# A change to a kernel

A Trainium2 kernel in raw Bass. Each change is traced through the code before it is run; then its result is given, and at the end why.

## The inputs

From the reference program:

~~~python
kernel_name = 'mk_dlrm_tower_d1_rec_r8_f54a12'
~~~

The reference program's inputs, by name, type and shape:

~~~text
r_dense_t: float32 [2048, 256]
ids: int32 [2048, 26]
tbl_0: float32 [12500, 64]
tbl_1: float32 [125000, 64]
tbl_2: float32 [1000, 64]
tbl_3: float32 [1250, 64]
tbl_4: float32 [1000, 64]
tbl_5: float32 [1000, 64]
tbl_6: float32 [12500, 64]
tbl_7: float32 [12500, 64]
tbl_8: float32 [12500, 64]
tbl_9: float32 [1000, 64]
tbl_10: float32 [1250, 64]
tbl_11: float32 [1000, 64]
tbl_12: float32 [1000, 64]
tbl_13: float32 [1000, 64]
tbl_14: float32 [1250, 64]
tbl_15: float32 [12500, 64]
tbl_16: float32 [1000, 64]
tbl_17: float32 [12500, 64]
tbl_18: float32 [1250, 64]
tbl_19: float32 [125000, 64]
tbl_20: float32 [125000, 64]
tbl_21: float32 [1250, 64]
tbl_22: float32 [1000, 64]
tbl_23: float32 [1000, 64]
tbl_24: float32 [1250, 64]
tbl_25: float32 [1250, 64]
W_top1: float32 [768, 512]
b_top1: float32 [512]
W_top2: float32 [512, 256]
b_top2: float32 [256]
W_top3: float32 [256, 1]
L0_rec_Wd: float32 [128, 256]
L0_rec_gd: float32 [128]
L0_rec_bd: float32 [128]
L0_rec_Ws: float32 [128, 64]
L0_rec_gs: float32 [128]
L0_rec_bs: float32 [128]
L0_rec_Wsi: float32 [32, 26]
L0_rec_gsi: float32 [32]
L0_rec_bsi: float32 [32]
L0_rec_Wl: float32 [512, 528]
L0_rec_gl: float32 [512]
L0_rec_bl: float32 [512]
~~~

## The kernel

This version passes the check below.

~~~python
from contextlib import ExitStack
import concourse.bass as bass
from concourse import mybir
FP32 = mybir.dt.float32
INT32 = mybir.dt.int32
ALU = mybir.AluOpType
ACT = mybir.ActivationFunctionType
AXX = mybir.AxisListType.X
P = 128
NF, D = 26, 64
E = 128
NP = 32
DD = 256
MAXD, DIMS = 512, 384
H1, H2 = 512, 256
EPS = 1e-5
NQ = 4
NJ = P // NQ
GRAM = NP + 2
ND = NP // 2
PAIR = ND * NP
ROWS = PAIR + 2 * NP
RC = 5
ZB_PAIR = ND * NP
ZB_X = (NP + ND) * NP
BATCHES = [range(0, 4), range(4, 7), range(7, 10), range(10, 13)]
HALVES = [range(0, 14), range(14, 26)]
ACT_FEATURES = 12
ACT_PIECES = 4
GATE = (1, 3, 4, 4)
def tri(i, j):
    return i * (i - 1) // 2 + j
def after(engine, sem, value):
    if value > 0:
        engine.wait_ge(sem, value)
def window(x, first, *dims):
    return bass.AP(x[:, 0:1].tensor, first, [x[:, 0:1].ap[0]] + [list(d) for d in dims])
def tower(nc, a, out):
    T = a["ids"].shape[0] // P
    tables = [a[f"tbl_{f}"] for f in range(NF)]
    with ExitStack() as ctx:
        def sb(name, shape, dt=FP32):
            return ctx.enter_context(nc.sbuf_tensor(name, shape, dt))
        def bank(name, shape):
            return ctx.enter_context(nc.psum_tensor(name, shape, FP32))
        def sem(name):
            return ctx.enter_context(nc.semaphore(name))
        ws = sb("ws", [P, D]); wsi = sb("wsi", [NP, NF]); wd = sb("wd", [P, DD])
        gs = sb("gs", [P, 1]); bs = sb("bs", [P, 1]); gd = sb("gd", [P, 1]); bd = sb("bd", [P, 1])
        gsi = sb("gsi", [P, NP]); bsi = sb("bsi", [P, NP]); gl = sb("gl", [P, 3]); bl = sb("bl", [P, 3])
        w1 = sb("w1", [P, 5, H1]); w2 = sb("w2", [P, 4, H2]); w3 = sb("w3", [P, 2]); w3p = sb("w3p", [P, 2, P])
        b1 = sb("b1", [P, 4]); b2 = sb("b2", [P, 2])
        ident = sb("ident", [P, P]); center = sb("center", [P, P]); center_p = sb("center_p", [NP, NP])
        ones = sb("ones", [P, P]); eps = sb("eps", [P, 1])
        wsc = sb("wsc", [P, 2, D]); wsg = sb("wsg", [P, 2, D])
        gram_w = sb("gram_w", [P, P]); projw = sb("projw", [P, E]); mix = sb("mix", [P, NQ * NP])
        bias_y = sb("bias_y", [P, NP]); wdt = sb("wdt", [P, 2, E]); wlt = sb("wlt", [P, RC, MAXD])
        wsq = sb("wsq", [P, 4, ROWS]); wex = sb("wex", [P, 4, 2 * NP])
        twice = sb("twice", [P, 2, 2 * NP]); gain = sb("gain", [P, ROWS]); gain_t = sb("gain_t", [P, RC])
        u1 = sb("u1", [P, 4, NP + 1]); u2 = sb("u2", [P, 4, NP]); u3 = sb("u3", [P, 4, NP])
        wmean = sb("wmean", [P, RC]); b1p = sb("b1p", [P, 4])
        idx = sb("idx", [P, T, NF], INT32)
        emb = [sb(f"emb{h}", [P, NF, D]) for h in range(2)]
        nrm = sb("nrm", [P, D, NP])
        byn = [sb(f"byn{h}", [P, NJ, D]) for h in range(2)]
        embt = sb("embt", [P, 4, P]); prod = [sb(f"prod{h}", [P, 8, D]) for h in range(2)]
        var_n = sb("var_n", [P, NF]); var_m = sb("var_m", [P, NF]); std_n = sb("std_n", [P, NF]); rstd_n = sb("rstd_n", [P, NF])
        mixed = [sb(f"mixed{h}", [P, 512]) for h in range(2)]
        yb = [sb(f"yb{h}", [P, 2, 16, NP]) for h in range(2)]
        sq = sb("sq", [P, 2, 16, NP])
        var_y = [sb(f"var_y{h}", [P, 32]) for h in range(2)]
        std_y = [sb(f"std_y{h}", [P, 32]) for h in range(2)]
        rstd_y = [sb(f"rstd_y{h}", [P, 32]) for h in range(2)]
        V = [sb(f"V{h}", [P, 2, 4, 4, NQ, GRAM]) for h in range(2)]
        zs = [sb(f"zs{h}", [P, GRAM, NJ]) for h in range(2)]
        zb = sb("zb", [P, ZB_X + 2 * NP])
        zt = sb("zt", [P, RC, P])
        dense = [sb(f"dense{h}", [P, DD]) for h in range(2)]
        dt = [sb(f"dt{h}", [P, 2, P]) for h in range(5)]
        ss_x = sb("ss_x", [P, 1]); sd_x = sb("sd_x", [P, 1]); r_x = sb("r_x", [P, 1])
        xn = sb("xn", [P, E]); xt = [sb(f"xt{h}", [P, P]) for h in range(3)]
        ss_o = sb("ss_o", [P, 1]); sq_o = sb("sq_o", [P, MAXD]); sd_o = sb("sd_o", [P, 1]); r_o = sb("r_o", [P, 1])
        z = sb("z", [P, DIMS]); z_t = sb("z_t", [P, 3, P])
        h1 = sb("h1", [P, 4, P]); h2 = sb("h2", [P, 2, P]); y_sb = sb("y_sb", [1, T, P])
        scratch = V[1][:, :, :, :, :, :].rearrange("p a b c d e -> p (a b c d e)")
        wl = scratch[:, 0:4 * 528].rearrange("p (o r) -> p o r", o=4)
        wtmp = scratch[:, 4 * 528:4 * 528 + 2 * ND * 2 * NP].rearrange("p (o d c) -> p o d c", o=2, d=ND)
        b_a, b_mix, b_y, b_z = bank("b_a", [P, 512]), bank("b_mix", [P, 512]), bank("b_y", [P, 2, 512]), bank("b_z", [P, 512])
        b_x, b_l0, b_l1 = bank("b_x", [P, 512]), bank("b_l0", [P, 512]), bank("b_l1", [P, 512])
        b_l = [b_l0, b_l1]
        w_rec, w_x, w_mlp, w_wl = sem("w_rec"), sem("w_x"), sem("w_mlp"), sem("w_wl")
        ident_ready, center_ready, const_chain = sem("ident_ready"), sem("center_ready"), sem("const_chain")
        wsc_mm, mixw_mm, gramw_mm, projw_mm, biasy_mm, wdt_mm, b1p_mm, gain_mm, wlt_mm = (
            sem("wsc_mm"), sem("mixw_mm"), sem("gramw_mm"), sem("projw_mm"), sem("biasy_mm"), sem("wdt_mm"), sem("b1p_mm"),
            sem("gain_mm"), sem("wlt_mm"))
        wsc_ready, mixw_ready, gramw_ready, projw_ready, wdt_ready, mlp_ready, wsq_zero, wsq_act, wsq_ready, gain_ready, wlt_ready = (
            sem("wsc_ready"), sem("mixw_ready"), sem("gramw_ready"), sem("projw_ready"), sem("wdt_ready"), sem("mlp_ready"),
            sem("wsq_zero"), sem("wsq_act"), sem("wsq_ready"), sem("gain_ready"), sem("wlt_ready"))
        idx_loaded = [sem(f"idx_loaded{h}") for h in range(2)]
        gathered = [[sem(f"gathered{h}{b}") for b in range(4)] for h in range(2)]
        emb_transposed, embt_copied, gw_done = sem("emb_transposed"), sem("embt_copied"), sem("gw_done")
        prod_done, varn_done, varm_done, stdn_done, rstdn_done, nrm_ready, act_nrm, byn_ready = (
            sem("prod_done"), sem("varn_done"), sem("varm_done"), sem("stdn_done"), sem("rstdn_done"), sem("nrm_ready"), sem("act_nrm"), sem("byn_ready"))
        mix_done, mixed_copied, proj_done = sem("mix_done"), sem("mixed_copied"), sem("proj_done")
        y_biased, y_squared, vary_done, stdy_done, rstdy_done, y_scaled = (
            sem("y_biased"), sem("y_squared"), sem("vary_done"), sem("stdy_done"), sem("rstdy_done"), sem("y_scaled"))
        gram_done, zs_copied, zb_ready, zt_done, zt_copied = (
            sem("gram_done"), sem("zs_copied"), sem("zb_ready"), sem("zt_done"), sem("zt_copied"))
        dense_loaded = [sem(f"dense_loaded{h}") for h in range(2)]
        x_transposed, dt_copied, x_projected, x_step, x_std, x_rstd, xn_done, xt_done, x_copied = (
            sem("x_transposed"), sem("dt_copied"), sem("x_projected"), sem("x_step"), sem("x_std"), sem("x_rstd"), sem("xn_done"),
            sem("xt_done"), sem("x_copied"))
        o_done, o_step, o_std, o_rstd, z_ready, zz_done, zz_copied = (
            sem("o_done"), sem("o_step"), sem("o_std"), sem("o_rstd"), sem("z_ready"), sem("zz_done"), sem("zz_copied"))
        h1_done, h1_relued, h2_done, h2_relued, y_done, y_copied, out_stored = (
            sem("h1_done"), sem("h1_relued"), sem("h2_done"), sem("h2_relued"), sem("y_done"), sem("y_copied"), sem("out_stored"))
        N_REC, N_X, N_MLP, N_WL = 4, 3, 8, 3
        ids_v = a["ids"].rearrange("(t p) f -> p t f", p=P)
        dense_v = a["r_dense_t"].rearrange("(t p) f -> t p f", p=P)
        out_v = out.rearrange("(t p) d -> d t p", t=T)
        def column(x):
            return x.rearrange("(p o) -> p o", o=1)
        def features(b):
            return range(2 * BATCHES[b][0], 2 * BATCHES[b][-1] + 2)
        def real(t):
            return 0 <= t < T
        def wsq_copies(parity):
            for p in range(parity, NP, 2):
                row, far = tri(p + 1, 0), max(0, p - ND)
                yield wsq[:, :, PAIR + p:PAIR + p + 1], wl[:, :, row:row + 1]
                if far:
                    yield window(wsq, (NP - 1 - p) * NP + p, (ROWS, 4), (NP, far)), wl[:, :, row + 1:row + 1 + far]
                if p:
                    yield (window(wsq, (p - far - 1) * NP + far, (ROWS, 4), (1 - NP, p - far)),
                           wl[:, :, row + 1 + far:row + 1 + p])
        block = ctx.enter_context(nc.Block())
        @block.sync
        def _(sp):
            def load(dst, src, s, slow=False):
                sp.dma_start(dst, src, allow_slow_non_contiguous=slow).then_inc(s, 16)
            load(idx[:, 0:1, :], ids_v[:, 0:1, :], idx_loaded[0])
            load(ws[:, :], a["L0_rec_Ws"], w_rec)
            load(gs[:, :], column(a["L0_rec_gs"]), w_rec)
            load(wsi[:, :], a["L0_rec_Wsi"], w_rec)
            load(bs[:, :], column(a["L0_rec_bs"]), w_rec)
            load(wd[:, :], a["L0_rec_Wd"], w_x)
            load(dense[0][:, :], dense_v[0], dense_loaded[0])
            load(idx[:, 1:T, :], ids_v[:, 1:T, :], idx_loaded[1])
            load(gd[:, :], column(a["L0_rec_gd"]), w_x)
            load(bd[:, :], column(a["L0_rec_bd"]), w_x)
            load(dense[1][:, :], dense_v[1], dense_loaded[1])
            sp.wait_ge(w_wl, 16 * N_WL)
            load(b2[:, :], a["b_top2"].rearrange("(c p) -> p c", p=P), w_mlp, True)
            load(gl[:, :], a["L0_rec_gl"][0:DIMS].rearrange("(c p) -> p c", p=P), w_mlp, True)
            load(bl[:, :], a["L0_rec_bl"][0:DIMS].rearrange("(c p) -> p c", p=P), w_mlp, True)
            load(b1[:, :], a["b_top1"].rearrange("(c p) -> p c", p=P), w_mlp, True)
            load(w3[:, :], a["W_top3"].rearrange("(c p) o -> p (c o)", p=P), w_mlp, True)
            load(w1[:, 0:3, :], a["W_top1"][0:DIMS, :].rearrange("(c p) m -> p c m", p=P), w_mlp)
            load(w1[:, 3:5, :], a["W_top1"][MAXD:, :].rearrange("(c p) m -> p c m", p=P), w_mlp)
            load(w2[:, :, :], a["W_top2"].rearrange("(c p) m -> p c m", p=P), w_mlp)
            for u in range(T + 3):
                if u + 2 < T:
                    sp.wait_ge(x_transposed, u + 1)
                    sp.dma_start(dense[u % 2][:, :], dense_v[u + 2]).then_inc(dense_loaded[u % 2], 16)
                if real(u - 3):
                    sp.wait_ge(y_copied, u - 2)
                    sp.dma_start(out_v[:, u - 3, :], y_sb[:, u - 3, :]).then_inc(out_stored, 16)
            sp.wait_ge(out_stored, 16 * T)
        @block.gpsimd
        def _(pool):
            nc.gpsimd.memset(ident[:, :], 0.0).then_inc(ident_ready, 1)
            pool.wait_ge(ident_ready, 1)
            nc.gpsimd.affine_select(out=ident[:, :], in_=ident[:, :], compare_op=ALU.not_equal, fill=1.0, base=0,
                                    pattern=[[-1, P]], channel_multiplier=1).then_inc(ident_ready, 1)
            for t in range(T):
                if t < 2:
                    pool.wait_ge(idx_loaded[t], 16)
                for b in range(4):
                    after(pool, nrm_ready, 2 * (t - 2) + b // 2 + 1)
                    if b == 0:
                        after(pool, act_nrm, ACT_PIECES * (t - 1))
                    after(pool, gram_done, 4 * (t - 2) + GATE[b])
                    for f in features(b):
                        pool.indirect_dma_start(out=emb[t % 2][:, f, :], out_offset=None, in_=tables[f],
                                                in_offset=bass.IndirectOffsetOnAxis(ap=idx[:, t, f:f + 1], axis=0)
                                                ).then_inc(gathered[t % 2][b], 16)
        @block.tensor
        def _(pe):
            def prepare():
                pe.wait_ge(w_rec, 16 * N_REC)
                pe.wait_ge(center_ready, 1)
                nc.tensor.matmul(b_a[:, 0:D], center[:, :], ws[:, :], start=True, stop=True).then_inc(wsc_mm, 1)
                nc.tensor.matmul(b_x[0:NF, 0:NP], wsi[:, :], center_p[:, :], start=True, stop=True).then_inc(mixw_mm, 1)
                pe.wait_ge(wsc_ready, 1)
                both = wsc[:, :, :].rearrange("p a d -> p (a d)")
                nc.tensor.matmul(b_y[:, 0, 0:P], both, both, start=True, stop=True).then_inc(gramw_mm, 1)
                nc.tensor.transpose(b_y[:, 1, 0:E], wsg[:, :, :].rearrange("p a d -> p (a d)"), ident[:, :]).then_inc(projw_mm, 1)
                pe.wait_ge(mixw_ready, 1)
                nc.tensor.matmul(b_z[:, 0:NP], ones[0:NF, :], mix[0:NF, 0:NP], start=True, stop=True).then_inc(biasy_mm, 1)
                pe.wait_ge(w_x, 16 * N_X)
                for c in range(2):
                    last = nc.tensor.matmul(b_mix[:, c * E:(c + 1) * E], wd[:, c * P:(c + 1) * P], center[:, :], start=True, stop=True)
                last.then_inc(wdt_mm, 1)
            def prepare_b1():
                pe.wait_ge(w_mlp, 16 * N_MLP)
                for m in range(4):
                    for c in range(3):
                        last = nc.tensor.matmul(b_l0[:, m:m + 1], w1[:, c, m * P:(m + 1) * P], bl[:, c:c + 1],
                                                start=(c == 0), stop=(c == 2))
                last.then_inc(b1p_mm, 1)
            def prepare_gain():
                pe.wait_ge(wsq_ready, 1)
                for c in range(RC):
                    n = min(P, ROWS - c * P)
                    last = nc.tensor.matmul(b_l1[0:n, c:c + 1], gain[:, c * P:c * P + n], ident[:, 0:1], start=True, stop=True)
                last.then_inc(gain_mm, 1)
            def prepare_wlt(c):
                if c == 0:
                    pe.wait_ge(mlp_ready, 1)
                if c == 1:
                    pe.wait_ge(gain_ready, 1)
                after(pe, wlt_ready, c - 1)
                for oc in range(4):
                    o = slice(oc * P, (oc + 1) * P)
                    if c < RC - 1:
                        last = nc.tensor.transpose(b_l[c % 2][:, o], wsq[:, oc, c * P:(c + 1) * P], ident[:, :])
                    else:
                        nc.tensor.transpose(b_l[c % 2][0:64, o], wsq[:, oc, PAIR:ROWS], ident[:, :], tile_position=(0, 0))
                        last = nc.tensor.matmul(b_l[c % 2][64:128, o], wex[:, oc, :], ident[:, :], start=True, stop=True, tile_position=(0, 64))
                last.then_inc(wlt_mm, 1)
            def transposes(t, b):
                pe.wait_ge(gathered[t % 2][b], 16 * len(features(b)) * (t // 2 + 1))
                after(pe, prod_done, 4 * t + b)
                for n, c in enumerate(BATCHES[b]):
                    last = nc.tensor.transpose(b_a[:, n * P:(n + 1) * P], emb[t % 2][:, 2 * c:2 * c + 2, :].rearrange("p n d -> p (n d)"),
                                               ident[:, :])
                last.then_inc(emb_transposed, 1)
            def norms(t, b):
                if t == 0 and b == 0:
                    pe.wait_ge(gramw_ready, 1)
                pe.wait_ge(embt_copied, 4 * t + b + 1)
                for n, c in enumerate(BATCHES[b]):
                    last = nc.tensor.matmul(b_a[:, n * P:(n + 1) * P], embt[:, n, :], gram_w[:, :], start=True, stop=True)
                last.then_inc(gw_done, 1)
            def mix_features(t, c):
                if c == 0:
                    pe.wait_ge(byn_ready, 2 * (t + 1))
                after(pe, mixed_copied, 4 * t + c)
                for m in range(4):
                    j = 8 * c + 2 * m
                    last = nc.tensor.matmul(b_mix[:, m * P:(m + 1) * P], byn[t % 2][:, j:j + 2, :].rearrange("p j d -> p (j d)"),
                                            mix[:, :], start=True, stop=True)
                last.then_inc(mix_done, 1)
            def project(t, c):
                if t == 0 and c == 0:
                    pe.wait_ge(projw_ready, 2)
                pe.wait_ge(mixed_copied, 4 * t + c + 1)
                after(pe, y_biased, 4 * t + c)
                for j2 in range(2):
                    r = slice(64 * j2, 64 * j2 + 64)
                    last = nc.tensor.matmul(b_y[:, j2, :], projw[r, :], mixed[c % 2][r, :], start=True, stop=True,
                                            tile_position=(64 * j2, 0))
                last.then_inc(proj_done, 1)
            def gram(t, c):
                if c == 0:
                    pe.wait_ge(x_copied, 2 * (t + 1))
                pe.wait_ge(y_scaled, 4 * t + c + 1)
                after(pe, zs_copied, 4 * t + c)
                for j in range(8):
                    for q in range(NQ):
                        v = V[t % 2][:, j % 2, c, j // 2, q, :]
                        last = nc.tensor.matmul(b_z[32 * q:32 * q + 32, GRAM * j:GRAM * (j + 1)], v[:, 0:NP], v, start=True, stop=True)
                last.then_inc(gram_done, 1)
            def dense_transposes(t):
                pe.wait_ge(dense_loaded[t % 2], 16 * (t // 2 + 1))
                if t == 0:
                    pe.wait_ge(mixw_ready, 1)
                after(pe, x_copied, 2 * t)
                for f in range(2):
                    last = nc.tensor.transpose(b_x[:, f * P:(f + 1) * P], dense[t % 2][:, f * P:(f + 1) * P], ident[:, :])
                last.then_inc(x_transposed, 1)
            def dense_project(t):
                if t == 0:
                    pe.wait_ge(wdt_ready, 1)
                pe.wait_ge(dt_copied, t + 1)
                for f in range(2):
                    last = nc.tensor.matmul(b_x[:, 2 * P:3 * P], dt[t % 5][:, f, :], wdt[:, f, :], start=(f == 0), stop=(f == 1))
                last.then_inc(x_projected, 1)
            def dense_back(t):
                pe.wait_ge(xn_done, t + 1)
                nc.tensor.transpose(b_x[:, 3 * P:4 * P], xn[:, :], ident[:, :]).then_inc(xt_done, 1)
            def pair_rows(t):
                if t == 0:
                    pe.wait_ge(wlt_ready, RC)
                pe.wait_ge(zb_ready, 3 * (t + 1))
                after(pe, h1_relued, 4 * (t - 1) + 2)
                for c in range(4):
                    last = nc.tensor.transpose(b_l0[:, c * P:(c + 1) * P], zb[:, ZB_PAIR + c * P:ZB_PAIR + (c + 1) * P], ident[:, :])
                last.then_inc(zt_done, 1)
            def x_rows(t):
                pe.wait_ge(zt_copied, 2 * t + 1)
                nc.tensor.transpose(b_l0[0:64, 0:P], zb[:, ZB_X:ZB_X + 2 * NP], ident[:, :], tile_position=(0, 0))
                nc.tensor.matmul(b_l0[64:96, 0:P], ones[:, 0:32], xt[t % 3][:, :], start=True, stop=True, tile_position=(0, 64)).then_inc(zt_done, 1)
            def interact(t):
                pe.wait_ge(zt_copied, 2 * t + 1)
                after(pe, y_copied, t)
                for c in range(RC - 1):
                    nc.tensor.matmul(b_l1[:, :], zt[:, c, :], wlt[:, c, :], start=(c == 0), stop=False)
            def interact_x(t):
                pe.wait_ge(zt_copied, 2 * (t + 1))
                nc.tensor.matmul(b_l1[:, :], zt[:, RC - 1, :], wlt[:, RC - 1, :], start=False, stop=True).then_inc(o_done, 1)
            def interact_back(t):
                pe.wait_ge(z_ready, t + 1)
                for c in range(3):
                    last = nc.tensor.transpose(b_l0[:, c * P:(c + 1) * P], z[:, c * P:(c + 1) * P], ident[:, :])
                last.then_inc(zz_done, 1)
            def layer1(t, k):
                pe.wait_ge(zz_copied, t + 1)
                for m in (2 * k, 2 * k + 1):
                    dst = b_l[k][:, (m % 2) * P:(m % 2 + 1) * P]
                    for n, c in enumerate((3, 4, 0, 1, 2)):
                        rhs = dt[t % 5][:, c - 3, :] if c > 2 else z_t[:, c, :]
                        last = nc.tensor.matmul(dst, w1[:, c, m * P:(m + 1) * P], rhs, start=(n == 0), stop=(n == 4))
                last.then_inc(h1_done, 1)
            def layer2(t):
                pe.wait_ge(h1_relued, 4 * (t + 1))
                for m in range(2):
                    for c in range(4):
                        last = nc.tensor.matmul(b_l1[:, (m + 2) * P:(m + 3) * P], w2[:, c, m * P:(m + 1) * P], h1[:, c, :],
                                                start=(c == 0), stop=(c == 3))
                last.then_inc(h2_done, 1)
            def layer3(t):
                pe.wait_ge(h2_relued, 2 * (t + 1))
                for c in range(2):
                    last = nc.tensor.matmul(b_l1[:, 0:P], w3p[:, c, :], h2[:, c, :], start=(c == 0), stop=(c == 1))
                last.then_inc(y_done, 1)
            prepare()
            for u in range(T + 3):
                t0, t1, t2, t3 = u, u - 1, u - 2, u - 3
                if real(t0):
                    transposes(t0, 0)
                    norms(t0, 0)
                if real(t1):
                    mix_features(t1, 0)
                if real(t2):
                    gram(t2, 3)
                if real(t1):
                    project(t1, 0)
                    mix_features(t1, 1)
                if real(t3):
                    layer2(t3)
                if real(t0):
                    transposes(t0, 1)
                if real(t1):
                    mix_features(t1, 2)
                    project(t1, 1)
                if real(t2):
                    pair_rows(t2)
                if real(t0):
                    norms(t0, 1)
                if u == 0:
                    prepare_b1()
                    prepare_gain()
                    prepare_wlt(0)
                    prepare_wlt(1)
                    prepare_wlt(2)
                    prepare_wlt(3)
                    prepare_wlt(4)
                if real(t3):
                    layer3(t3)
                if real(t1):
                    dense_back(t1)
                if real(t2):
                    x_rows(t2)
                if real(t1):
                    project(t1, 2)
                if real(t2):
                    interact(t2)
                if real(t0):
                    transposes(t0, 2)
                if real(t1):
                    gram(t1, 0)
                if real(t2):
                    interact_x(t2)
                if real(t0):
                    norms(t0, 2)
                if real(t1):
                    mix_features(t1, 3)
                    project(t1, 3)
                if real(t0):
                    dense_transposes(t0)
                    transposes(t0, 3)
                if real(t2):
                    interact_back(t2)
                if real(t0):
                    norms(t0, 3)
                if real(t1):
                    gram(t1, 1)
                if real(t2):
                    layer1(t2, 0)
                if real(t1):
                    gram(t1, 2)
                if real(t0):
                    dense_project(t0)
                if real(t2):
                    layer1(t2, 1)
        @block.scalar
        def _(act):
            act.dma_start(wl[:, :, :], a["L0_rec_Wl"].rearrange("(c p) r -> p c r", p=P)).then_inc(w_wl, 16)
            act.dma_start(gsi[:, :], a["L0_rec_gsi"].rearrange("(o p) -> o p", o=1).broadcast_to([P, NP])).then_inc(w_wl, 16)
            act.dma_start(bsi[:, :], a["L0_rec_bsi"].rearrange("(o p) -> o p", o=1).broadcast_to([P, NP])).then_inc(w_wl, 16)
            def prepare_wsq():
                act.wait_ge(wsq_zero, 1)
                act.wait_ge(w_wl, 16 * N_WL)
                for dst, src in wsq_copies(1):
                    last = nc.scalar.activation(dst, src, ACT.Copy)
                last.then_inc(wsq_act, 1)
            def copy_embt(t, b):
                n = len(BATCHES[b])
                act.wait_ge(emb_transposed, 4 * t + b + 1)
                after(act, gw_done, 4 * t + b)
                nc.scalar.activation(embt[:, 0:n, :], b_a[:, 0:n * P].rearrange("p (c l) -> p c l", l=P), ACT.Copy).then_inc(embt_copied, 1)
            def deviation_n(t, k):
                f = HALVES[k]
                act.wait_ge(varm_done, 2 * t + k + 1)
                after(act, rstdn_done, 2 * (t - 1) + k + 1)
                nc.scalar.activation(std_n[:, f[0]:f[-1] + 1], var_m[:, f[0]:f[-1] + 1], ACT.Sqrt, bias=eps[:, 0:1]).then_inc(stdn_done, 1)
            def normalize(t, lo, hi):
                act.wait_ge(rstdn_done, 2 * t + 1)
                after(act, byn_ready, 2 * t)
                for f in range(lo, hi):
                    last = nc.scalar.activation(nrm[:, :, f], emb[t % 2][:, f, :], ACT.Copy, scale=rstd_n[:, f:f + 1])
                last.then_inc(act_nrm, 1)
            def copy_mixed(t, c):
                act.wait_ge(mix_done, 4 * t + c + 1)
                after(act, proj_done, 4 * t + c - 1)
                nc.scalar.activation(mixed[c % 2][:, :], b_mix[:, :], ACT.Copy).then_inc(mixed_copied, 1)
            def square_y(t, c):
                act.wait_ge(y_biased, 4 * t + c + 1)
                after(act, vary_done, 4 * t + c)
                nc.scalar.activation(sq[:, :, :, :], yb[c % 2][:, :, :, :], ACT.Square, scale=NP ** -0.5).then_inc(y_squared, 1)
            def deviation_y(t, c):
                act.wait_ge(vary_done, 4 * t + c + 1)
                after(act, rstdy_done, 4 * t + c - 1)
                nc.scalar.activation(std_y[c % 2][:, :], var_y[c % 2][:, :], ACT.Sqrt, bias=eps[:, 0:1]).then_inc(stdy_done, 1)
            def copy_zs(t, c):
                act.wait_ge(gram_done, 4 * t + c + 1)
                if c == 0:
                    after(act, zb_ready, 3 * (t - 1))
                nc.scalar.activation(zs[t % 2][:, :, 8 * c:8 * c + 8].rearrange("p c j -> p j c"),
                                     b_z[:, 0:8 * GRAM].rearrange("p (j c) -> p j c", c=GRAM), ACT.Copy).then_inc(zs_copied, 1)
            def copy_dt(t):
                act.wait_ge(x_transposed, t + 1)
                after(act, h1_done, 2 * (t - 4))
                nc.scalar.activation(dt[t % 5][:, :, :], b_x[:, 0:2 * P].rearrange("p (f b) -> p f b", f=2), ACT.Copy).then_inc(dt_copied, 1)
            def deviation_x(t):
                act.wait_ge(x_projected, t + 1)
                after(act, x_std, t)
                nc.scalar.activation(sq_o[:, 0:E], b_x[:, 2 * P:3 * P], ACT.Square, accum_out=ss_x[:, :]).then_inc(x_step, 1)
                act.wait_ge(x_step, t + 1)
                after(act, x_rstd, t)
                nc.scalar.activation(sd_x[:, :], ss_x[:, :], ACT.Sqrt, bias=eps[:, 0:1], scale=1.0 / E).then_inc(x_std, 1)
            def scale_x(t):
                act.wait_ge(x_rstd, t + 1)
                after(act, xt_done, t)
                nc.scalar.activation(xn[:, :], b_x[:, 2 * P:3 * P], ACT.Copy, scale=r_x[:, 0:1]).then_inc(xn_done, 1)
            def copy_x(t):
                act.wait_ge(xt_done, t + 1)
                after(act, gram_done, 4 * (t - 1))
                after(act, zt_done, 2 * (t - 2))
                if t == 1:
                    act.wait_ge(wsq_ready, 1)
                src = b_x[:, 3 * P:4 * P]
                nc.scalar.activation(V[t % 2][:, :, :, :, :, NP].rearrange("e h c m q -> e q (c m) h"),
                                     src.rearrange("e (q a h) -> e q a h", q=NQ, h=2), ACT.Identity, scale=gd[:, 0:1], bias=bd[:, 0:1]
                                     ).then_inc(x_copied, 1)
                nc.scalar.activation(xt[t % 3][:, :], src, ACT.Identity, scale=gd[:, 0:1], bias=bd[:, 0:1]).then_inc(x_copied, 1)
            def copy_pairs(t):
                act.wait_ge(zt_done, 2 * t + 1)
                after(act, o_done, t)
                nc.scalar.activation(zt[:, 0:4, :], b_l0[:, :].rearrange("p (c b) -> p c b", c=4), ACT.Copy).then_inc(zt_copied, 1)
            def copy_x_rows(t):
                act.wait_ge(zt_done, 2 * t + 2)
                nc.scalar.activation(zt[0:96, 4, :], b_l0[0:96, 0:P], ACT.Copy).then_inc(zt_copied, 1)
            def deviation_o(t):
                act.wait_ge(o_done, t + 1)
                after(act, o_std, t)
                nc.scalar.activation(sq_o[:, :], b_l1[:, :], ACT.Square, accum_out=ss_o[:, :]).then_inc(o_step, 1)
                act.wait_ge(o_step, t + 1)
                after(act, o_rstd, t)
                nc.scalar.activation(sd_o[:, :], ss_o[:, :], ACT.Sqrt, bias=eps[:, 0:1], scale=1.0 / MAXD).then_inc(o_std, 1)
            def scale_o(t):
                act.wait_ge(o_rstd, t + 1)
                after(act, zz_done, t)
                nc.scalar.activation(z[:, :], b_l1[:, 0:DIMS], ACT.Copy, scale=r_o[:, 0:1]).then_inc(z_ready, 1)
            def copy_z(t):
                act.wait_ge(zz_done, t + 1)
                after(act, h1_done, 2 * t)
                nc.scalar.activation(z_t[:, :, :], b_l0[:, 0:DIMS].rearrange("p (c b) -> p c b", c=3), ACT.Copy).then_inc(zz_copied, 1)
            def relu1(t, k):
                act.wait_ge(h1_done, 2 * t + k + 1)
                after(act, h2_done, t)
                for m in (2 * k, 2 * k + 1):
                    nc.scalar.activation(h1[:, m, :], b_l[k][:, (m % 2) * P:(m % 2 + 1) * P], ACT.Relu, bias=b1p[:, m:m + 1]).then_inc(h1_relued, 1)
            def relu2(t):
                act.wait_ge(h2_done, t + 1)
                after(act, y_done, t)
                for m in range(2):
                    nc.scalar.activation(h2[:, m, :], b_l1[:, (m + 2) * P:(m + 3) * P], ACT.Relu, bias=b2[:, m:m + 1]).then_inc(h2_relued, 1)
            def copy_y(t):
                act.wait_ge(y_done, t + 1)
                nc.scalar.activation(y_sb[:, t, :], b_l1[0:1, 0:P], ACT.Copy).then_inc(y_copied, 1)
            prepare_wsq()
            for u in range(T + 3):
                t0, t1, t2, t3 = u, u - 1, u - 2, u - 3
                if real(t0):
                    copy_embt(t0, 0)
                if real(t3):
                    relu1(t3, 1)
                if real(t1):
                    copy_mixed(t1, 0)
                if real(t2):
                    copy_zs(t2, 3)
                if real(t1):
                    copy_mixed(t1, 1)
                    square_y(t1, 0)
                if real(t3):
                    relu2(t3)
                if real(t0):
                    copy_embt(t0, 1)
                if real(t1):
                    scale_x(t1)
                    copy_mixed(t1, 2)
                    deviation_y(t1, 0)
                if real(t2):
                    copy_pairs(t2)
                if real(t1):
                    square_y(t1, 1)
                if real(t3):
                    copy_y(t3)
                if real(t1):
                    copy_x(t1)
                if real(t2):
                    copy_x_rows(t2)
                if real(t0):
                    copy_embt(t0, 2)
                if real(t1):
                    deviation_y(t1, 1)
                    square_y(t1, 2)
                if real(t0):
                    deviation_n(t0, 0)
                if real(t1):
                    copy_zs(t1, 0)
                if real(t2):
                    deviation_o(t2)
                if real(t1):
                    copy_mixed(t1, 3)
                    deviation_y(t1, 2)
                if real(t0):
                    normalize(t0, 0, 4)
                if real(t2):
                    scale_o(t2)
                if real(t0):
                    copy_embt(t0, 3)
                if real(t2):
                    copy_z(t2)
                if real(t1):
                    square_y(t1, 3)
                if real(t0):
                    normalize(t0, 4, 7)
                    normalize(t0, 7, 10)
                if real(t1):
                    copy_zs(t1, 1)
                if real(t0):
                    deviation_n(t0, 1)
                    normalize(t0, 10, 12)
                if real(t1):
                    deviation_y(t1, 3)
                if real(t0):
                    copy_dt(t0)
                if real(t2):
                    relu1(t2, 0)
                if real(t1):
                    copy_zs(t1, 2)
                if real(t0):
                    deviation_x(t0)
        @block.vector
        def _(dve):
            chain = [0]
            def link(ins):
                chain[0] += 1
                ins.then_inc(const_chain, 1)
                dve.wait_ge(const_chain, chain[0])
            def prepare():
                nc.vector.memset(gram_w[:, :], 0.0)
                nc.vector.memset(mix[:, :], 0.0)
                link(nc.vector.memset(ones[:, :], 1.0))
                dve.wait_ge(ident_ready, 2)
                nc.vector.tensor_scalar(center[:, :], ident[:, :], -1.0 / E, None, ALU.add)
                nc.vector.tensor_scalar(center_p[:, :], ident[0:NP, 0:NP], -1.0 / NP, None, ALU.add).then_inc(center_ready, 1)
                nc.vector.memset(eps[:, :], EPS)
                nc.vector.memset(wsq[:, :, :], 0.0).then_inc(wsq_zero, 1)
                dve.wait_ge(w_rec, 16 * N_REC)
                dve.wait_ge(wsc_mm, 1)
                for h in range(2):
                    nc.vector.tensor_copy(wsc[:, h, :], b_a[:, 0:D])
                    last = nc.vector.tensor_scalar(wsg[:, h, :], b_a[:, 0:D], gs[:, 0:1], None, ALU.mult)
                last.then_inc(wsc_ready, 1)
                dve.wait_ge(mixw_mm, 1)
                for q in range(NQ):
                    last = nc.vector.tensor_copy(mix[32 * q:32 * q + NF, NP * q:NP * (q + 1)], b_x[0:NF, 0:NP])
                last.then_inc(mixw_ready, 1)
                dve.wait_ge(gramw_mm, 1)
                for h in range(2):
                    r = slice(64 * h, 64 * h + 64)
                    last = nc.vector.tensor_scalar(gram_w[r, r], b_y[r, 0, r], 1.0 / E, None, ALU.mult)
                last.then_inc(gramw_ready, 1)
                dve.wait_ge(projw_mm, 1)
                nc.vector.tensor_copy(projw[:, :], b_y[:, 1, 0:E]).then_inc(projw_ready, 1)
                dve.wait_ge(biasy_mm, 1)
                nc.vector.tensor_scalar(bias_y[:, :], b_z[:, 0:NP], bs[:, 0:1], None, ALU.mult).then_inc(projw_ready, 1)
                dve.wait_ge(wdt_mm, 1)
                nc.vector.tensor_copy(wdt[:, :, :], b_mix[:, 0:2 * E].rearrange("p (c e) -> p c e", c=2)).then_inc(wdt_ready, 1)
                nc.vector.memset(nrm[:, :, NF:NP], 0.0)
                nc.vector.memset(zt[96:128, RC - 1, :], 1.0)
                nc.vector.memset(w3p[:, :, :], 0.0)
                nc.vector.memset(V[0][:, :, :, :, :, NP + 1], 1.0)
            def prepare_mlp():
                dve.wait_ge(w_mlp, 16 * N_MLP)
                dve.wait_ge(b1p_mm, 1)
                nc.vector.tensor_tensor(b1p[:, :], b_l0[:, 0:4], b1[:, :], ALU.add)
                for c in range(3):
                    nc.vector.tensor_scalar(w1[:, c, :], w1[:, c, :], gl[:, c:c + 1], None, ALU.mult)
                nc.vector.tensor_copy(w3p[:, :, 0], w3[:, :]).then_inc(mlp_ready, 1)
            def prepare_wsq():
                dve.wait_ge(wsq_zero, 1)
                dve.wait_ge(w_wl, 16 * N_WL)
                for dst, src in wsq_copies(0):
                    last = nc.vector.tensor_copy(dst, src)
                link(last)
                link(nc.vector.memset(wex[:, :, :], 0.0))
            def fold(k):
                o = slice(2 * k, 2 * k + 2)
                w = wsq[:, o, 0:PAIR].rearrange("k o (d c) -> k o d c", c=NP)
                if k == 0:
                    dve.wait_ge(wsq_act, 1)
                    nc.vector.tensor_copy(twice[:, 0, 0:NP], bsi[:, :])
                    nc.vector.tensor_copy(twice[:, 0, NP:2 * NP], bsi[:, :])
                    nc.vector.tensor_copy(twice[:, 1, 0:NP], gsi[:, :])
                    link(nc.vector.tensor_copy(twice[:, 1, NP:2 * NP], gsi[:, :]))
                by_c = bsi[:, :].unsqueeze(1).unsqueeze(1).broadcast_to([P, 2, ND, NP])
                by_p = window(twice, 1, (0, 2), (1, ND), (1, NP))
                link(nc.vector.tensor_tensor(wtmp[:, :, :, 0:NP], w, by_p, ALU.mult))
                link(nc.vector.tensor_reduce(u1[:, o, 0:NP], wtmp[:, :, :, 0:NP].rearrange("k o d c -> k o c d"), AXX, ALU.add))
                nc.vector.tensor_tensor(wtmp[:, :, :, 0:NP], w, by_c, ALU.mult)
                link(nc.vector.tensor_tensor(wtmp[:, :, :, NP:2 * NP], w, by_c, ALU.mult))
                moved = window(V[1], 4 * 528 + NP - 1, (2 * PAIR, 2), (1, NP), (2 * NP - 1, ND))
                link(nc.vector.tensor_reduce(u2[:, o, :], moved, AXX, ALU.add))
                link(nc.vector.tensor_tensor(wtmp[:, :, 0, 0:NP], wsq[:, o, PAIR:PAIR + NP],
                                             bsi[:, :].unsqueeze(1).broadcast_to([P, 2, NP]), ALU.mult))
                link(nc.vector.tensor_reduce(u1[:, o, NP:NP + 1], wtmp[:, :, 0, 0:NP], AXX, ALU.add))
            def fold_sums():
                link(nc.vector.tensor_tensor(wsq[:, :, PAIR + NP:ROWS], u1[:, :, 0:NP], u2[:, :, :], ALU.add))
                link(nc.vector.tensor_tensor(u3[:, :, :], u2[:, :, :], bsi[:, :].unsqueeze(1).broadcast_to([P, 4, NP]), ALU.mult))
                link(nc.vector.tensor_reduce(wex[:, :, NP:NP + 1], u3[:, :, :], AXX, ALU.add))
                link(nc.vector.tensor_scalar(wex[:, :, NP:NP + 1], wex[:, :, NP:NP + 1], float(E), None, ALU.mult))
                nc.vector.tensor_copy(wex[:, :, 0:1], u1[:, :, NP:NP + 1])
                g = gain[:, 0:PAIR].rearrange("k (d c) -> k d c", c=NP)
                nc.vector.tensor_tensor(g, gsi[:, :].unsqueeze(1).broadcast_to([P, ND, NP]),
                                        window(twice, 2 * NP + 1, (1, ND), (1, NP)), ALU.mult)
                nc.vector.tensor_copy(gain[:, PAIR:ROWS].rearrange("k (c p) -> k c p", p=NP),
                                      gsi[:, :].unsqueeze(1).broadcast_to([P, 2, NP])).then_inc(wsq_ready, 1)
                nc.vector.memset(V[1][:, :, :, :, :, NP + 1], 1.0)
            def prepare_gain():
                dve.wait_ge(gain_mm, 1)
                nc.vector.tensor_copy(gain_t[:, 0:4], b_l1[:, 0:4])
                nc.vector.tensor_copy(gain_t[0:64, 4:5], b_l1[0:64, 4:5])
                link(nc.vector.memset(gain_t[64:128, 4:5], 1.0))
                nc.vector.tensor_copy(u3[:, 0, 0:1], gain_t[:, 0:1]).then_inc(gain_ready, 1)
            def prepare_wlt(c):
                dve.wait_ge(wlt_mm, c + 1)
                link(nc.vector.tensor_reduce(wmean[:, c:c + 1], b_l[c % 2][:, :], AXX, ALU.add))
                link(nc.vector.tensor_scalar(wmean[:, c:c + 1], wmean[:, c:c + 1], -1.0 / MAXD, None, ALU.mult))
                nc.vector.tensor_scalar(wlt[:, c, :], b_l[c % 2][:, :], wmean[:, c:c + 1], gain_t[:, c:c + 1], ALU.add, ALU.mult
                                        ).then_inc(wlt_ready, 1)
            def norms(t, b):
                n = len(features(b))
                f0 = features(b)[0]
                dve.wait_ge(gw_done, 4 * t + b + 1)
                after(dve, varn_done, 4 * t + b - 1)
                nc.vector.tensor_tensor(prod[b % 2][:, 0:n, :], b_a[:, 0:n * D].rearrange("p (n d) -> p n d", d=D),
                                        emb[t % 2][:, f0:f0 + n, :], ALU.mult).then_inc(prod_done, 1)
                dve.wait_ge(prod_done, 4 * t + b + 1)
                after(dve, varm_done, 2 * (t - 1) + b // 2 + 1)
                nc.vector.tensor_reduce(var_n[:, f0:f0 + n], prod[b % 2][:, 0:n, :], AXX, ALU.add).then_inc(varn_done, 1)
            def bound_n(t, k):
                f = HALVES[k]
                dve.wait_ge(varn_done, 4 * t + 2 * k + 2)
                after(dve, stdn_done, 2 * (t - 1) + k + 1)
                nc.vector.tensor_scalar(var_m[:, f[0]:f[-1] + 1], var_n[:, f[0]:f[-1] + 1], 0.0, None, ALU.max).then_inc(varm_done, 1)
            def normalize(t, k):
                f0, n = HALVES[k][0], len(HALVES[k])
                dve.wait_ge(stdn_done, 2 * t + k + 1)
                after(dve, nrm_ready, 2 * (t - 1) + k + 1)
                if k == 0:
                    after(dve, act_nrm, ACT_PIECES * t)
                nc.vector.reciprocal(rstd_n[:, f0:f0 + n], std_n[:, f0:f0 + n]).then_inc(rstdn_done, 1)
                dve.wait_ge(rstdn_done, 2 * t + k + 1)
                after(dve, byn_ready, 2 * t)
                for f in range(max(f0, ACT_FEATURES), f0 + n, 2):
                    last = nc.vector.tensor_tensor(nrm[:, :, f:f + 2].rearrange("p d n -> p n d"), emb[t % 2][:, f:f + 2, :],
                                                   rstd_n[:, f:f + 2].unsqueeze(2).broadcast_to([P, 2, D]), ALU.mult)
                last.then_inc(nrm_ready, 1)
            def shuffle(t):
                dve.wait_ge(nrm_ready, 2 * (t + 1))
                dve.wait_ge(act_nrm, ACT_PIECES * (t + 1))
                after(dve, mix_done, 4 * (t - 1))
                for k in range(2):
                    d = slice(k * D // 2, (k + 1) * D // 2)
                    nc.vector.transpose(byn[t % 2][:, :, d].rearrange("p j d -> p d j"), nrm[:, d, :]).then_inc(byn_ready, 1)
            def add_bias(t, c):
                dve.wait_ge(proj_done, 4 * t + c + 1)
                after(dve, y_scaled, 4 * t + c - 1)
                nc.vector.tensor_tensor(yb[c % 2][:, :, :, :].rearrange("e h s p -> e (h s) p"),
                                        b_y[:, :, :].rearrange("e h (s p) -> e (h s) p", p=NP),
                                        bias_y[:, :].unsqueeze(1).broadcast_to([P, 32, NP]), ALU.add).then_inc(y_biased, 1)
            def variance(t, c):
                dve.wait_ge(y_squared, 4 * t + c + 1)
                after(dve, stdy_done, 4 * t + c - 1)
                nc.vector.tensor_reduce(var_y[c % 2][:, :], sq[:, :, :, :].rearrange("e h s p -> e (h s) p"), AXX, ALU.add).then_inc(vary_done, 1)
            def scale(t, c):
                dve.wait_ge(stdy_done, 4 * t + c + 1)
                after(dve, y_scaled, 4 * t + c - 1)
                nc.vector.reciprocal(rstd_y[c % 2][:, :], std_y[c % 2][:, :]).then_inc(rstdy_done, 1)
                dve.wait_ge(rstdy_done, 4 * t + c + 1)
                after(dve, gram_done, 4 * (t - 2) + c + 1)
                for j2 in range(2):
                    for m in range(0, 4, 2):
                        s = 16 * j2 + 4 * m
                        last = nc.vector.tensor_tensor(V[t % 2][:, j2, c, m:m + 2, :, 0:NP].rearrange("e m q p -> e (m q) p"),
                                                       yb[c % 2][:, j2, 4 * m:4 * m + 8, :],
                                                       rstd_y[c % 2][:, s:s + 8].unsqueeze(2).broadcast_to([P, 8, NP]), ALU.mult)
                last.then_inc(y_scaled, 1)
            def by_sample(t):
                dve.wait_ge(zs_copied, 4 * (t + 1))
                after(dve, zt_done, 2 * t)
                src = zs[t % 2]
                nc.vector.transpose(window(zb, (ND - 1) * NP, (1 - NP, ND), (NP, NP)), src[:, 0:ND, :]).then_inc(zb_ready, 1)
                nc.vector.transpose(window(zb, (ND - 1 - ND + NP) * NP + ND, (1 - NP, ND), (-ND * NP, 2), (NP, ND)), src[:, ND:NP, :]
                                    ).then_inc(zb_ready, 1)
                nc.vector.transpose(zb[:, ZB_X:ZB_X + 2 * NP].rearrange("k (c p) -> k c p", p=NP), src[:, NP:GRAM, :]).then_inc(zb_ready, 1)
            def recip_x(t):
                dve.wait_ge(x_std, t + 1)
                after(dve, xn_done, t)
                nc.vector.reciprocal(r_x[:, :], sd_x[:, :]).then_inc(x_rstd, 1)
            def recip_o(t):
                dve.wait_ge(o_std, t + 1)
                after(dve, z_ready, t)
                nc.vector.reciprocal(r_o[:, :], sd_o[:, :]).then_inc(o_rstd, 1)
            prepare()
            prepare_wsq()
            fold(0)
            for u in range(T + 2):
                t0, t1, t2 = u, u - 1, u - 2
                if real(t0):
                    norms(t0, 0)
                if u == 0:
                    fold(1)
                    prepare_mlp()
                    fold_sums()
                if real(t1):
                    add_bias(t1, 0)
                if real(t2):
                    by_sample(t2)
                if real(t1):
                    variance(t1, 0)
                    add_bias(t1, 1)
                if real(t0):
                    norms(t0, 1)
                if u == 0:
                    prepare_gain()
                    prepare_wlt(0)
                    prepare_wlt(1)
                    prepare_wlt(2)
                    prepare_wlt(3)
                if real(t1):
                    scale(t1, 0)
                    add_bias(t1, 2)
                if real(t0):
                    bound_n(t0, 0)
                if real(t1):
                    variance(t1, 1)
                    scale(t1, 1)
                    variance(t1, 2)
                if real(t0):
                    norms(t0, 2)
                    normalize(t0, 0)
                if u == 0:
                    prepare_wlt(4)
                if real(t2):
                    recip_o(t2)
                if real(t1):
                    add_bias(t1, 3)
                    scale(t1, 2)
                if real(t0):
                    norms(t0, 3)
                    bound_n(t0, 1)
                if real(t1):
                    variance(t1, 3)
                if real(t0):
                    normalize(t0, 1)
                    shuffle(t0)
                if real(t1):
                    scale(t1, 3)
                if real(t0):
                    recip_x(t0)
_NAMES = (["r_dense_t", "ids"] + [f"tbl_{f}" for f in range(NF)] + ["W_top1", "b_top1", "W_top2", "b_top2", "W_top3"]
          + [f"L0_rec_{n}" for n in ("Wd", "gd", "bd", "Ws", "gs", "bs", "Wsi", "gsi", "bsi", "Wl", "gl", "bl")])
def kernel(**inputs):
    import numpy as np
    import concourse.bacc as bacc
    from concourse.bass_utils import run_bass_kernel_spmd
    nc = bacc.Bacc("TRN2", target_bir_lowering=False, num_devices=1)
    arrays, aps = {}, {}
    for name in _NAMES:
        x = np.ascontiguousarray(inputs[name])
        arrays[f"in_{name}"] = x
        aps[name] = nc.dram_tensor(f"in_{name}", x.shape, mybir.dt.from_np(x.dtype), kind="ExternalInput").ap()
    out = nc.dram_tensor("out_y", (inputs["ids"].shape[0], 1), FP32, kind="ExternalOutput").ap()
    tower(nc, aps, out)
    result = run_bass_kernel_spmd(nc, [arrays], core_ids=[0])
    return result.results[0]["out_y"]
~~~

## The check

Each version is built for the chip and then run in the instruction-level simulator with its race detector on. The run must end, and the outputs must be finite and agree with the reference within bounds. A version can fail by a data race, a semaphore race, a deadlock, NaN or inf, wrong values, a read of memory that it has not written, or a refusal by the build. The simulator fills memory that was never written with NaN and refuses most reads of bytes that still belong to an earlier tile.

## Change 1, to the kernel above

~~~diff
--- before.py
+++ after.py
@@ -347,6 +347,8 @@
                 if real(t1):
                     project(t1, 0)
                     mix_features(t1, 1)
+                if u == 1:
+                    prepare_wlt(0)
                 if real(t3):
                     layer2(t3)
                 if real(t0):
@@ -354,36 +356,38 @@
                 if real(t1):
                     mix_features(t1, 2)
                     project(t1, 1)
+                if u == 1:
+                    prepare_wlt(1)
                 if real(t2):
                     pair_rows(t2)
                 if real(t0):
                     norms(t0, 1)
+                if u == 1:
+                    prepare_wlt(2)
+                if real(t3):
+                    layer3(t3)
+                if real(t1):
+                    dense_back(t1)
+                if real(t2):
+                    x_rows(t2)
+                if real(t1):
+                    project(t1, 2)
+                if real(t2):
+                    interact(t2)
+                if real(t0):
+                    transposes(t0, 2)
+                if real(t1):
+                    gram(t1, 0)
+                if u == 1:
+                    prepare_wlt(3)
+                if real(t2):
+                    interact_x(t2)
+                if real(t0):
+                    norms(t0, 2)
                 if u == 0:
                     prepare_b1()
-                    prepare_gain()
-                    prepare_wlt(0)
-                    prepare_wlt(1)
-                    prepare_wlt(2)
-                    prepare_wlt(3)
+                if u == 1:
                     prepare_wlt(4)
-                if real(t3):
-                    layer3(t3)
-                if real(t1):
-                    dense_back(t1)
-                if real(t2):
-                    x_rows(t2)
-                if real(t1):
-                    project(t1, 2)
-                if real(t2):
-                    interact(t2)
-                if real(t0):
-                    transposes(t0, 2)
-                if real(t1):
-                    gram(t1, 0)
-                if real(t2):
-                    interact_x(t2)
-                if real(t0):
-                    norms(t0, 2)
                 if real(t1):
                     mix_features(t1, 3)
                     project(t1, 3)
@@ -402,6 +406,8 @@
                     gram(t1, 2)
                 if real(t0):
                     dense_project(t0)
+                if u == 0:
+                    prepare_gain()
                 if real(t2):
                     layer1(t2, 1)
         @block.scalar
@@ -759,15 +765,12 @@
                 nc.vector.reciprocal(r_o[:, :], sd_o[:, :]).then_inc(o_rstd, 1)
             prepare()
             prepare_wsq()
-            fold(0)
             for u in range(T + 2):
                 t0, t1, t2 = u, u - 1, u - 2
                 if real(t0):
                     norms(t0, 0)
                 if u == 0:
-                    fold(1)
-                    prepare_mlp()
-                    fold_sums()
+                    fold(0)
                 if real(t1):
                     add_bias(t1, 0)
                 if real(t2):
@@ -775,17 +778,19 @@
                 if real(t1):
                     variance(t1, 0)
                     add_bias(t1, 1)
+                if u == 1:
+                    prepare_wlt(0)
                 if real(t0):
                     norms(t0, 1)
                 if u == 0:
-                    prepare_gain()
-                    prepare_wlt(0)
+                    fold(1)
+                if u == 1:
                     prepare_wlt(1)
-                    prepare_wlt(2)
-                    prepare_wlt(3)
                 if real(t1):
                     scale(t1, 0)
                     add_bias(t1, 2)
+                if u == 1:
+                    prepare_wlt(2)
                 if real(t0):
                     bound_n(t0, 0)
                 if real(t1):
@@ -796,12 +801,17 @@
                     norms(t0, 2)
                     normalize(t0, 0)
                 if u == 0:
-                    prepare_wlt(4)
+                    prepare_mlp()
+                    fold_sums()
+                if u == 1:
+                    prepare_wlt(3)
                 if real(t2):
                     recip_o(t2)
                 if real(t1):
                     add_bias(t1, 3)
                     scale(t1, 2)
+                if u == 1:
+                    prepare_wlt(4)
                 if real(t0):
                     norms(t0, 3)
                     bound_n(t0, 1)
@@ -814,6 +824,8 @@
                     scale(t1, 3)
                 if real(t0):
                     recip_x(t0)
+                if u == 0:
+                    prepare_gain()
 _NAMES = (["r_dense_t", "ids"] + [f"tbl_{f}" for f in range(NF)] + ["W_top1", "b_top1", "W_top2", "b_top2", "W_top3"]
           + [f"L0_rec_{n}" for n in ("Wd", "gd", "bd", "Ws", "gs", "bs", "Wsi", "gsi", "bsi", "Wl", "gl", "bl")])
 def kernel(**inputs):
~~~

### Trace

1. The hunks, in order.
   - PE, u=1 after `mix_features(t1, 1)`: `prepare_wlt(0)` (b_l0, `mlp_ready`, `wlt_mm`).
   - PE, u=1 after `project(t1, 1)`: `prepare_wlt(1)` (b_l1, `gain_ready`). After `norms(t0, 1)`: `prepare_wlt(2)`. After `gram(t1, 0)`: `prepare_wlt(3)`. After `norms(t0, 2)`: `prepare_b1` at u=0 and `prepare_wlt(4)` at u=1.
   - PE, end of u=0 after `dense_project`: `prepare_gain` (b_l1, `wsq_ready`, `gain_mm`).
   - DVE: `fold(0)` moves behind `norms(0,0)`, `fold(1)` behind `norms(0,1)`, `prepare_mlp` and `fold_sums` behind `normalize(0,0)`, `prepare_gain` to the end of u=0.
   - DVE, u=1: `prepare_wlt(0..4)` behind `add_bias(0,1)`, `norms(1,1)`, `add_bias(0,2)`, `normalize(1,0)` and `scale(0,2)`.
   The listed order of the other PE and DVE calls is unchanged.

2. Deadlock at u=0? PE runs batches 0 to 2, each `transposes(0,b)` waiting `prod_done` = b. Then come `prepare_b1` (`w_mlp` 128), `dense_transposes`, `transposes(0,3)` (`prod_done` 3), `norms(0,3)`, `dense_project` and `prepare_gain` (`wsq_ready` 1). DVE meets `fold(0)` with `wsq_act` 1, which ACT gives in `prepare_wsq()` before its loop. ACT waits there for `wsq_zero`, set in DVE `prepare()`. `fold(1)` has only chain waits. DVE `normalize(0,0)` needs `stdn_done` 1 from ACT, which needs `varm_done` 1 from `bound_n(0,0)`, already issued.

3. DVE `prepare_mlp` waits `b1p_mm` 1. PE reaches `prepare_b1` needing `prod_done` up to 2 and `embt_copied` 3 only; both come before DVE `prepare_mlp`. The `w_mlp` loads wait on `w_wl` alone, 48 from three ACT DMAs. This wait is met.

4. End of u=0: does DVE `recip_x(0)` stand against PE `prepare_gain`? `recip_x` needs `x_std` 1, which needs `x_projected` 1. PE issues `dense_project(0)` before `prepare_gain`. `prepare_gain` on PE needs `wsq_ready`, incremented in `fold_sums`, well ahead of `recip_x` on DVE. DVE `prepare_gain` needs `gain_mm`, and nothing PE does before it needs anything later on DVE. u=0 ends.

5. u=1, first part. PE: `transposes(1,0)` wants `prod_done` 4, `mix_features(0,0)` wants `byn_ready` 2, both from u=0. `project(0,0)` gives `proj_done` 1; `prepare_wlt(0)` wants `mlp_ready` 1, already given. DVE: `norms(1,0)`, `add_bias(0,0)`, `variance(0,0)` (`y_squared` 1 from ACT), `add_bias(0,1)` with `proj_done` 2. PE `project(0,1)` needs `mixed_copied` 2 and `y_biased` 1, and `transposes(1,1)` needs `prod_done` 5, given by `norms(1,0)`. So DVE gets to `prepare_wlt(0)` with `wlt_mm` 1.

6. PE `prepare_wlt(1)` wants `gain_ready` 1 and no `wlt_ready` (c-1 = 0). `norms(1,1)` wants `embt_copied` 6; ACT reaches it after `square_y(0,0)`, which needs only `y_biased` 1. `prepare_wlt(2)` wants `wlt_ready` 1, from DVE after `add_bias(0,1)`. Could `project(0,2)` wait in a ring? It wants `mixed_copied` 3 and `y_biased` 2, and before it `dense_back(0)` wants `xn_done` 1 from ACT `scale_x(0)`, which stands on `x_rstd` 1 of u=0. No ring forms.

7. DVE next: `norms(1,1)` `gw_done` 6, `prepare_wlt(1)` `wlt_mm` 2, `scale(0,0)` `stdy_done` 1, `add_bias(0,2)` `proj_done` 3, `prepare_wlt(2)` `wlt_mm` 3. PE `gram(0,0)` wants `y_scaled` 1, issued on DVE ahead of `add_bias(0,2)`, and `x_copied` 2, for which ACT `copy_x(0)` needs `xt_done` 1. PE is already past `dense_back`. PE `prepare_wlt(3)` wants `wlt_ready` 2, from DVE `prepare_wlt(1)`; satisfied.

8. Second part. DVE `variance(0,1)`, `scale(0,1)`, `variance(0,2)` stand on ACT squares and roots behind `y_biased` 2 and 3. `norms(1,2)` wants `gw_done` 7, given by PE `norms(1,2)` right after `prepare_wlt(3)`. DVE `prepare_wlt(3)` wants `wlt_mm` 4. PE `prepare_wlt(4)` wants `wlt_ready` 3, from DVE `prepare_wlt(2)`, earlier in DVE's queue. `add_bias(0,3)` wants `proj_done` 4: PE `project(0,3)` needs `mixed_copied` 4 and `y_biased` 3. ACT passes `copy_zs(0,0)` on `gram_done` 1 first. DVE `prepare_wlt(4)` then finds `wlt_mm` 5. No cycle.

9. Do the banks clash? b_l0 holds the b1 product; DVE reads it in `prepare_mlp` before the `.then_inc(mlp_ready, 1)` that `prepare_wlt(0)` waits for. b_l1 holds the gain columns, read before `gain_ready`, which c=1 waits for. Cases 2, 3, 4 each wait `wlt_ready` c-1, so the drain of the same bank two cases back has finished. The Trainium skill's PSUM page makes two engines in one bank and quadrant an error, so these waits matter; every one survives the move inside its function.

10. Other PE users of b_l0 and b_l1 at u=1: `pair_rows`, `x_rows`, `interact`, `interact_x`, `interact_back`, `layer1` are under `real(t2)`, `layer2` and `layer3` under `real(t3)`; with u=1, t2 = -1 and t3 = -2, so none runs. At u=2 `pair_rows(0)` waits `wlt_ready` 5 before any write, and `interact(0)` follows it on PE. That also covers the first reads of `wlt`. The ACT readers follow `zt_done` and `o_done`.

11. Does the scratch in V[1] live too long now? `wl` and `wtmp` alias V[1]. First V[1] writers for real data are `copy_x(1)` on ACT and `scale(1, c)` on DVE, both at u=2. ACT has `if t == 1: act.wait_ge(wsq_ready, 1)`, incremented after the last linked `wtmp` reduction. DVE's `scale` comes later in its own queue, and linked waits cover the scratch work. u=1 writes V[0] only. The memset of column NP+1 follows in `fold_sums`; it touches other columns than `copy_x(1)`, and `gram(1,0)` is behind `y_scaled` 5 from the same DVE queue. ACT's reads of `wl` ended by `wsq_act`, waited in `fold(0)`.

12. Same-engine hazards on DVE. The fold steps use `link`, which numbers itself at emission, so reordering keeps waits exact. `twice` is written under k=0 before k=1. `u1`, `u2` are linked before `fold_sums`. `gain_t` is followed by a linked memset, and its readers come a round later. `prepare_wlt` links `wmean` twice before use. `norms` buffers keep their own `prod_done` and `varn_done` waits and share nothing with folding.

13. Weights: `prepare_mlp` scales `w1` after `b1p_mm`; `layer1(0,0)` at u=2 is behind PE's `mlp_ready` wait in `prepare_wlt(0)`. `w3p` is written before the same increment. `b1p` reaches ACT `relu1` through `h1_done`. PE reads `wsq`, `wex`, `gain` only after its `wsq_ready` wait in `prepare_gain`, which precedes all wlt work. Two rounds u=0 and u=1 exist in both loops, which run over `range(T + 3)` on PE and `range(T + 2)` on DVE.

14. No fault was found. The riskiest access is the late `prepare_wlt(4)` write of b_l0 and the `wlt` table being ready by round 2; `pe.wait_ge(wlt_ready, RC)` in `pair_rows` closes it. The interleaving of waits at u=1 yields no cycle. The forecast is that the version passes.

Verdict before the run: it passes the check (chance of passing: 93 in 100).

### Result

The version passed the check. It also gave the right result on a Trainium2 chip.

## Why change 1 passed

A near version deadlocked:

~~~text
DeadlockException: Deadlock detected!
simulate(): machine quiescent with 59 timeline(s) still parked — deadlock:
  core 0 I-1574: parked on SemWait { wait: SyncWait { sync_type: semaphore, id: 165, ant_name: Some("dt_copied"), wait_mode: sem_ge_imm, wait_value: Some(1), wait_reg: None }, receive_overhead_ns: 29 }
  core 0 I-300: parked on SemWait { wait: SyncWait { sync_type: semaphore, id: 146, ant_name: Some("act_nrm"), wait_mode: sem_ge_imm, wait_value: Some(4), wait_reg: None }, receive_overhead_ns: 8 }
[cut]
~~~

From that version to this one:

~~~diff
--- before.py
+++ after.py
@@ -385,4 +385,6 @@
                 if real(t0):
                     norms(t0, 2)
+                if u == 0:
+                    prepare_b1()
                 if u == 1:
                     prepare_wlt(4)
@@ -406,5 +408,4 @@
                     dense_project(t0)
                 if u == 0:
-                    prepare_b1()
                     prepare_gain()
                 if real(t2):
~~~

The easiest break is in round u=0. DVE now calls `prepare_mlp` between `normalize(0,0)` and `norms(0,3)`, and it blocks there on `dve.wait_ge(b1p_mm, 1)`. PE must therefore issue `prepare_b1()` before anything that needs later DVE work. This version places it after `norms(t0, 2)`. PE has by then needed `prod_done` 2 at most, and DVE's `norms(0,2)` and `normalize(0,0)` both precede `prepare_mlp`.

The near version called `prepare_b1()` after `dense_project(t0)`. The first parked wait, `dt_copied` 1, is PE's `pe.wait_ge(dt_copied, t + 1)` in `dense_project(0)`. `copy_dt(0)` stands behind `deviation_n(0,1)` on ACT, which waits `varm_done` 2. That comes from `bound_n(0,1)` on DVE, behind `prepare_mlp`, which waits for the unissued `prepare_b1()`. The ring is PE, ACT, DVE, PE.

The second wait, `act_nrm` 4, is likely Pool at t=2, b=0: only three of four pieces precede `deviation_n(0,1)`, so the count stays at 3. The message gives wait names and values; the engines and the ring come from the code. The rule, from the code: each engine runs its own list in order, so a producer must not stand behind a wait that its consumer's later work has to meet.

The trace in hindsight. The forecast was right. Step 3 decided it: PE reaches `prepare_b1` on `prod_done` 2, before DVE needs `b1p_mm`. Step 4 separately covers `dense_project` before `prepare_gain`.

Step 3 is false in "needing `prod_done` up to 2 and `embt_copied` 3 only": PE also waits on `gathered`, `gramw_ready` and the waits of `prepare()`, and `prepare_b1` on `w_mlp` 128. All are met without later DVE work.

Step 12 is false in "its readers come a round later": `nc.vector.tensor_copy(u3[:, 0, 0:1], gain_t[:, 0:1])` reads `gain_t` directly after the linked memset, whose wait protects it.

The result settles the doubts about cycles at u=0 and u=1. No step rested on left-out lines.

To carry over. When setup work moves into a pipelined loop, follow each moved wait through every engine's order: here the PE call that raises `b1p_mm` must precede any PE wait that depends, even through ACT, on DVE work behind `prepare_mlp`.
